# A change to a kernel

A Trainium2 kernel in Tile for eight cores. Each change is traced through the code before it is run; then its result is given, and at the end why.

## The inputs

From the reference program:

~~~python
kernel_name = 'mk_prb_d2_jaxref_r4_605626'
~~~

The reference program's inputs, by name, type and shape, before any split over the cores:

~~~text
L0_attn_x: bfloat16 [2, 2048, 256]
L0_attn_Wq: bfloat16 [256, 256]
L0_attn_bq: bfloat16 [256]
L0_attn_Wk: bfloat16 [256, 256]
L0_attn_bk: bfloat16 [256]
L0_attn_Wv: bfloat16 [256, 256]
L0_attn_bv: bfloat16 [256]
L0_attn_Wo: bfloat16 [256, 256]
L0_attn_bo: bfloat16 [256]
L0_ffn_router_w: bfloat16 [8, 256]
L0_ffn_w1: bfloat16 [8, 256, 512]
L0_ffn_w2: bfloat16 [8, 512, 256]
L1_attn_Wq: bfloat16 [256, 256]
L1_attn_bq: bfloat16 [256]
L1_attn_Wk: bfloat16 [256, 256]
L1_attn_bk: bfloat16 [256]
L1_attn_Wv: bfloat16 [256, 256]
L1_attn_bv: bfloat16 [256]
L1_attn_Wo: bfloat16 [256, 256]
L1_attn_bo: bfloat16 [256]
L1_ffn_Wg: bfloat16 [8, 256]
L1_ffn_W1: bfloat16 [8, 512, 256]
L1_ffn_W2: bfloat16 [8, 256, 512]
L1_ffn_W3: bfloat16 [8, 512, 256]
~~~

## The kernel

This version passes the check below. Parts that the changes do not touch are left out, as marked.

~~~python
import numpy as np
import concourse.bass as bass
import concourse.tile as tile
from concourse import mybir
from concourse.libnrt import PhysicalAddress, get_dma_mask_from_physical, logical_to_physical_core_id
from concourse.kernels.custom_comms.mesh import (
    tile_mesh_allgather_device,
    tile_mesh_alltoall_device,
)
F32, F16, BF16 = mybir.dt.float32, mybir.dt.float16, mybir.dt.bfloat16
ALU, ACT, AX = mybir.AluOpType, mybir.ActivationFunctionType, mybir.AxisListType
ALL8 = ("core_a", "core_b", "hbm")
GROUPS = [list(range(8))]
NE, NT, CAP, KSEL = 8, 4, 64, 512
ROUNDS = 8
EPS = 1e-5
def input_shard_spec():
    return {
        "L0_attn_x": ("core_a", ("core_b", "hbm"), None),
        "L1_ffn_W1": (ALL8, None, None),
        "L1_ffn_W2": (ALL8, None, None),
        "L1_ffn_W3": (ALL8, None, None),
    }
def _consts():
# ... lines 25 to 32 left out
    step = np.tile(np.repeat(r, 9), (128, 1))
    c32 = np.concatenate([blk, hot, offs, doff, step], 1).astype(np.float32)
    freq = 1.0 / 10000.0 ** np.array([0.0, 2.0])
    pos = (np.arange(8)[:, None, None] % 4) * 512 + np.arange(4)[None, None, :] * 128 + p[None, :, None]
# ... lines 37 to 44 left out
def kernel(tc, ins, outs):
# ... lines 46 to 52 left out
    with ExitStack() as st:
        pool = lambda name, bufs, **k: st.enter_context(tc.tile_pool(name=name, bufs=bufs, **k))
        cst = pool("cst", 1)
        wts = pool("wts", 1)
        act = pool("act", 1)
        rot = pool("rot", 3)
        sm = pool("sm", 2)
        psA = pool("psA", 4, space=bass.MemoryType.PSUM)
        psB = pool("psB", 2, space=bass.MemoryType.PSUM)
        psC = pool("psC", 2, space=bass.MemoryType.PSUM)
        def T(p, shape, dt, name, **k):
            return p.tile(shape, dt, name=name, **k)
        def after(inst, prev):
            tc.add_manual_dep(inst.ins, prev.ins.name, mybir.DependencyInfo(mybir.DependencyClass.NoSync, mybir.DependencyReason.DATA))
            return inst
        def preload(func, prev=None):
            inst = s.preload_act_table(func)
            if prev is not None:
                after(inst, prev)
            return inst
# ... lines 73 to 84 left out
        bqkv = T(wts, [128, 768], BF16, "bqkv")
# ... lines 86 to 92 left out
        w1s = T(wts, [128, NE, 2, 512], BF16, "w1s")
# ... lines 94 to 122 left out
        onesb = T(cst, [128, 128], BF16, "onesb")
        identb = T(cst, [128, 128], BF16, "identb")
# ... lines 125 to 132 left out
        epst = T(cst, [128, 1], F32, "epst")
# ... lines 134 to 137 left out
        diag(identt, onest)
        def late_constants():
            g.memset(onesft[:], 1.0)
            diag(identft, onesft)
            diag(trit, onest, ALU.is_gt)
            g.iota(iott[:], pattern=[[1, CAP]], base=0, channel_multiplier=0, allow_small_or_imprecise_dtypes=True)
            g.tensor_copy(out=hotc[:], in_=hot9)
            g.memset(phalf[:], 0.5)
        hotc = T(cst, [128, 9], F16, "hotc")
        ident, tri, ones, iota, identf, onesf = identt[:], trit[:], onest[:], iott[:], identft[:], onesft[:]
        def ln_tiles(src, dst, mv, rstd, i0, n, on_act=()):
            for i in range(i0, i0 + n):
                stats = T(sm, [128, 6], F32, "stats")
                v.bn_stats(out=stats[:], in_=src(i))
                v.bn_aggr(out=mv[:, i, :], in_=stats[:])
            rs = rstd[:, i0 : i0 + n]
            root = s.activation(out=rs, in_=mv[:, i0 : i0 + n, 1], func=ACT.Sqrt, bias=epst[:, 0:1])
            v.reciprocal(out=rs, in_=rs)
            for i in range(i0, i0 + n):
                if i in on_act:
                    nb = T(sm, [128, 1], F32, "nb")
                    v.scalar_tensor_tensor(out=nb[:], in0=mv[:, i, 0:1], scalar=-1.0, in1=rstd[:, i : i + 1], op0=ALU.mult, op1=ALU.mult)
                    s.activation(out=dst[:, i, :], in_=src(i), func=ACT.Identity, scale=rstd[:, i : i + 1], bias=nb[:, 0:1])
                else:
                    v.tensor_scalar(out=dst[:, i, :], in0=src(i), scalar1=mv[:, i, 0:1], scalar2=rstd[:, i : i + 1], op0=ALU.subtract, op1=ALU.mult)
            return root
        def warm(n):
            pw = T(psC, [128, 4, 128], F32, "pw", tag="c")
            for _ in range(n):
                t.matmul(pw[:], lhsT=onesb[:], rhs=onesb[:].unsqueeze(1).to_broadcast([128, 4, 128]), start=True, stop=True)
        def transpose_pair(dst, src, i0, idn, dt, eng):
            pp = T(psC, [128, 2, 256], dt, "pp", tag="c")
            for ii in range(2):
                for k in range(2):
                    t.transpose(pp[:, k, ii * 128 : ii * 128 + 128], src[:, i0 + ii, k * 128 : k * 128 + 128], idn)
            return eng(dst[:, :, i0 * 128 : i0 * 128 + 256], pp[:])
        vcopy = lambda o, i: v.tensor_copy(out=o, in_=i)
        scopy = lambda o, i: s.copy(out=o, in_=i)
        wrg = T(cst, [128, 2, 16], BF16, "wrg")
        xT = T(act, [128, 2, 512], BF16, "xT", tag="xT")
        xn = T(act, [128, NT, 256], F16, "xn")
        xnT = T(act, [128, 2, 512], F16, "xnT")
        mv0 = T(act, [128, NT, 2], F32, "mv0")
        rstd0 = T(act, [128, NT], F32, "rstd0")
        qkv = T(act, [128, NT, 768], F16, "qkv")
        qT = T(act, [128, 2, 512], F16, "qT")
        mine = T(wts, [128, 3, 1024], BF16, "mine")
        share13 = T(wts, [128, 8, 2, 1024], BF16, "share13")
# ... lines 186 to 188 left out
        acc = T(act, [128, NT, 256], F32, "acc")
        bo1 = T(wts, [128, 256], F32, "bo1")
        bqk1 = T(cst, [128, 4], F32, "bqk1")
        wgrep = T(cst, [128, 2, 2, 8, 8, 2], BF16, "wgrep")
# ... lines 193 to 196 left out
        mk0 = T(act, [128, NT, 8], F16, "mk0")
        wr = T(act, [128, NT, 8], F32, "wr")
        f2 = lambda a: a.rearrange("p i e -> p (i e)")
        xg0 = T(act, [128, 2, 8, NT, CAP], F16, "xg0", tag="xg")
        ysc0 = T(act, [128, 4, NT, 256], F16, "ysc0", tag="ysc")
        def new_slots():
            P = T(act, [128, NT, 8, CAP], F16, "P")
            Pw = T(act, [128, NT, 8, CAP], F16, "Pw")
            PT = T(act, [128, NT, 4, 128], F16, "PT")
            return P, Pw, PT
        def positions(mk, windowed):
            pp = T(psC, [128, NT, 8], F32, "ppos", tag="c")
            t.matmul(f2(pp[:]), lhsT=tri, rhs=f2(mk[:]), start=True, stop=not windowed)
            if windowed:
                t.matmul(pp[:, 1::2, :], lhsT=ones, rhs=mk[:, 0::2, :], start=False, stop=True)
            pos = T(act, [128, NT, 8], F16, "pos")
            pos0 = T(sm, [128, NT, 8], F32, "pos0")
            v.tensor_scalar(out=pos0[:], in0=mk[:], scalar1=-1.0, scalar2=1024.0, op0=ALU.add, op1=ALU.mult)
            v.tensor_tensor(out=pos[:], in0=pp[:], in1=pos0[:], op=ALU.add)
            return pos
        def onehot(P, pos, i0, n, eng):
            eng.tensor_tensor(out=P[:, i0 : i0 + n], in0=iota.unsqueeze(1).unsqueeze(1).to_broadcast([128, n, 8, CAP]), in1=pos[:, i0 : i0 + n].unsqueeze(3).to_broadcast([128, n, 8, CAP]), op=ALU.is_equal)
        def weighted(Pw, P, w, i0, n, eng):
            eng.tensor_tensor(out=Pw[:, i0 : i0 + n], in0=P[:, i0 : i0 + n], in1=w[:, i0 : i0 + n].unsqueeze(3).to_broadcast([128, n, 8, CAP]), op=ALU.mult)
        def slots_t(PT, Pw, i0):
            pt_ = T(psC, [128, 2, 4, 128], F16, "ppt1", tag="c")
            for ii in range(2):
                for q in range(4):
                    t.transpose(pt_[:, ii, q, :], Pw[:, i0 + ii, 2 * q : 2 * q + 2, :].rearrange("p e c -> p (e c)"), ident)
            scopy(PT[:, i0 : i0 + 2], pt_[:])
# ... lines 227 to 239 left out
        def project0(i):
            pq = T(psA, [128, 512], F32, "pq", tag="a")
            pv = T(psC, [128, 256], F32, "pv", tag="c")
            for k in range(2):
                t.matmul(pq[:], lhsT=xnT[:, k, i * 128 : i * 128 + 128], rhs=wqkv[:, k, 0:512], start=(k == 0), stop=(k == 1))
            for k in range(2):
                t.matmul(pv[:], lhsT=xnT[:, k, i * 128 : i * 128 + 128], rhs=wqkv[:, k, 512:768], start=(k == 0), stop=(k == 1))
            v.tensor_tensor(out=qkv[:, i, 0:512], in0=pq[:], in1=bqkv[:, 0:512], op=ALU.add)
            v.tensor_tensor(out=qkv[:, i, 512:768], in0=pv[:], in1=bqkv[:, 512:768], op=ALU.add)
            rope(i)
        def router_logits():
            wsum = T(psC, [128, 8], F32, "wsum", tag="c")
            for k in range(2):
                t.matmul(wsum[:], lhsT=onesb[:], rhs=wrg[:, k, 0:8], start=(k == 0), stop=(k == 1))
            wsums = T(sm, [128, 8], F32, "wsums")
            v.tensor_copy(out=wsums[:], in_=wsum[:])
            lgp = T(psC, [128, NT, 8], F32, "lgp", tag="c")
            for i in range(NT):
                for k in range(2):
                    t.matmul(lgp[:, i, :], lhsT=xT[:, k, i * 128 : i * 128 + 128], rhs=wrg[:, k, 0:8], start=(k == 0), stop=(k == 1))
            lg = T(act, [128, NT, 8], F32, "lg")
            mws = T(sm, [128, NT, 8], F32, "mws")
            v.tensor_tensor(out=mws[:], in0=wsums[:].unsqueeze(1).to_broadcast([128, NT, 8]), in1=mv0[:, :, 0:1].to_broadcast([128, NT, 8]), op=ALU.mult)
            v.tensor_tensor(out=lg[:], in0=lgp[:], in1=mws[:], op=ALU.subtract)
            top = T(act, [128, NT, 8], F32, "top")
            for i in range(NT):
                v.max(out=top[:, i, :], in_=lg[:, i, :])
            v.tensor_tensor(out=mk0[:], in0=lg[:], in1=top[:, :, 1:2].to_broadcast([128, NT, 8]), op=ALU.is_ge)
            return lg, top
        def router_weights(lg, top):
            g.tensor_tensor(out=lg[:], in0=lg[:], in1=top[:, :, 0:1].to_broadcast([128, NT, 8]), op=ALU.subtract)
            g.tensor_tensor(out=lg[:], in0=lg[:], in1=rstd0[:].unsqueeze(2).to_broadcast([128, NT, 8]), op=ALU.mult)
            rexp = s.activation(out=lg[:], in_=lg[:], func=ACT.Exp)
            preload(ACT.Sqrt, rexp)
            g.tensor_tensor(out=lg[:], in0=lg[:], in1=mk0[:], op=ALU.mult)
            den = T(sm, [128, NT], F32, "den")
            v.reduce_sum(out=den[:], in_=lg[:], axis=AX.X)
            v.reciprocal(out=den[:], in_=den[:])
            g.tensor_scalar(out=den[:], in0=den[:], scalar1=64.0, scalar2=None, op0=ALU.mult)
            g.tensor_tensor(out=wr[:], in0=lg[:], in1=den[:].unsqueeze(2).to_broadcast([128, NT, 8]), op=ALU.mult)
        def kv_product():
            kvp = T(psC, [128, 2, 128], F32, "kvp", tag="c")
            for h in range(2):
# ... lines 283 to 289 left out
            tile_mesh_allgather_device(tc, kva[:], kvc[:].rearrange("p h j -> p (h j)"), "R p f -> S p R f", replica_groups=GROUPS)
        def own_expert(j):
            pp = T(psB, [128, 1024], BF16, "ppw", tag="b")
            if j < 2:
# ... lines 294 to 300 left out
            s.copy(out=mine[:, j, :], in_=pp[:])
        def share_up():
            tile_mesh_allgather_device(tc, share13[:].rearrange("p r j f -> p r (j f)"), mine[:, 0:2].rearrange("p j f -> p (j f)"), "R p f -> S p R f", replica_groups=GROUPS)
        def share_down():
            tile_mesh_allgather_device(tc, share2[:], mine[:, 2], "R p f -> S p R f", replica_groups=GROUPS)
        def layer1_prep():
            ptb = T(psC, [128, 6], BF16, "ptb", tag="c")
            t.transpose(ptb[:], b1r[:], identb[:6, :6])
            v.tensor_copy(out=bqk1[:], in_=ptb[:, 0:4])
            bvt = T(cst, [128, 2], BF16, "bvt")
            v.tensor_copy(out=bvt[:], in_=ptb[:, 4:6])
            pbo = T(psC, [128, 256], F32, "pbo", tag="c")
            for h in range(2):
                t.matmul(pbo[:], lhsT=bvt[:, h : h + 1].to_broadcast([128, 128]), rhs=wo[:, 1, h, :], start=(h == 0), stop=(h == 1))
            v.tensor_tensor(out=bo1[:], in0=pbo[:], in1=bo2[:, 1, :], op=ALU.add)
            sq = T(sm, [128, 2, 8], F32, "sq")
            g.tensor_tensor(out=sq[:], in0=wrg[:, :, 8:16], in1=wrg[:, :, 8:16], op=ALU.mult)
            pnw = T(psC, [128, 8], F32, "pnw", tag="c")
            for k in range(2):
                t.matmul(pnw[:], lhsT=onesf, rhs=sq[:, k, :], start=(k == 0), stop=(k == 1))
            nw8 = T(sm, [128, 8], F32, "nw8")
            nw = T(sm, [128, 1], F32, "nw")
            v.scalar_tensor_tensor(out=nw8[:], in0=pnw[:], scalar=16.2 * 16.2, in1=pc[:, 24:32], op0=ALU.mult, op1=ALU.mult, accum_out=nw[:])
            g.tensor_tensor(out=nw[:], in0=nw[:], in1=phalf[:], op=ALU.pow)
            v.tensor_scalar(out=steps[:].rearrange("p r q -> p (r q)"), in0=stepc, scalar1=nw[:, 0:1], scalar2=None, op0=ALU.mult)
            v.tensor_scalar(out=doffr[:], in0=doff, scalar1=nw[:, 0:1], scalar2=None, op0=ALU.mult)
            v.tensor_scalar(out=th[:, 0:1], in0=offs[:, 0:1], scalar1=-1.0, scalar2=nw[:, 0:1], op0=ALU.add, op1=ALU.mult)
            g.memset(wgrep[:], 0.0)
            for k in range(2):
                for hv in range(2):
                    g.tensor_copy(out=wgrep[:, k, hv, :, :, hv], in_=wrg[:, k, 8:16].unsqueeze(2).to_broadcast([128, 8, 8]))
        def kv_matrix():
            g.tensor_tensor(out=kva[:], in0=kva[:], in1=pc[:, 16:24].unsqueeze(2).to_broadcast([128, 8, 32]), op=ALU.mult)
            kvs = T(sm, [128, 2, 16], F32, "kvs")
            v.reduce_sum(out=kvs[:], in_=kva[:].rearrange("p r (h j) -> p h j r", h=2), axis=AX.X)
            kvbd = T(sm, [128, 2, 8, 16], BF16, "kvbd")
            for h in range(2):
                g.tensor_tensor(out=kvbd[:, h], in0=kvs[:, h, :].unsqueeze(1).to_broadcast([128, 8, 16]), in1=blk.unsqueeze(2).to_broadcast([128, 8, 16]), op=ALU.mult)
            pm = T(psC, [128, 2, 256], F32, "pm", tag="c")
            for h in range(2):
                t.matmul(pm[:, h, :], lhsT=kvbd[:, h].rearrange("p b j -> p (b j)"), rhs=wo[:, 0, h, :], start=True, stop=True)
            s.activation(out=mm[:], in_=pm[:], func=ACT.Copy, scale=0.25)
        def gather0(i):
            for k in range(2):
                pg = T(psA, [128, 8, CAP], F32, "pg", tag="a")
                t.matmul(pg[:].rearrange("p e c -> p (e c)"), lhsT=xn[:, i, k * 128 : k * 128 + 128], rhs=P0[:, i].rearrange("p e c -> p (e c)"), start=True, stop=True)
                (scopy if k else vcopy)(xg0[:, k, :, i, :], pg[:])
        def up0(e):
            h0 = T(rot, [128, 4, NT * CAP], F16, "h0", bufs=4)
            for m2 in range(2):
# ... lines 351 to 358 left out
            return h0
        def down0(q, hs):
            for i2 in range(2):
                py = T(psB, [128, 2, 256], F32, "py", tag="b")
                for ii in range(2):
                    i = i2 * 2 + ii
                    for m in range(4):
                        for ee in range(2):
                            last = t.matmul(py[ee * 64 : ee * 64 + 64, ii, :], lhsT=hs[ee][:, m, i * CAP : i * CAP + CAP], rhs=w2s[:, 2 * q + ee, m, :], start=(m == 0), stop=(m == 3))
                (vcopy if i2 else scopy)(ysc0[:, q, i2 * 2 : i2 * 2 + 2, :], py[:])
            return last
        with tc.manual_schedule(engines={mybir.EngineType.PE}):
            warm(3)
            for i0 in (0, 2):
                transpose_pair(xT, x, i0, identb[:], BF16, scopy)
            pt = T(psC, [128, 2, 16], BF16, "pt", tag="c")
            for k in range(2):
                t.transpose(pt[:, k, :], rw[:, k * 128 : k * 128 + 128], identb[:16, :16])
            v.tensor_copy(out=wrg[:], in_=pt[:])
            for i0 in (0, 2):
                ln_tiles(lambda i: x[:, i, :], xn, mv0, rstd0, i0, 2)
            warm(2)
            lg, top = router_logits()
            for i0 in (0, 2):
                copied = transpose_pair(xnT, xn, i0, ident, F16, scopy)
            preload(ACT.Exp, copied)
            late_constants()
            project0(0)
            pos = positions(mk0, False)
            P0, Pw0, PT0 = new_slots()
            for i in range(NT):
                onehot(P0, pos, i, 1, v)
            project0(1)
            router_weights(lg, top)
            own_expert(0)
            for i in range(NT):
                gather0(i)
            hs = [up0(0)]
            project0(2)
            hs.append(up0(1))
            project0(3)
            for i0 in (0, 2):
                weighted(Pw0, P0, wr, i0, 2, g)
            for q in range(4):
                nxt = []
                if q < 3:
                    nxt.append(up0(2 * q + 2))
                if q == 0:
                    own_expert(1)
                if q < 3:
                    nxt.append(up0(2 * q + 3))
                if q == 0:
                    kv_product()
                    share_up()
                if q == 1:
                    slots_t(PT0, Pw0, 0)
                if q == 2:
                    slots_t(PT0, Pw0, 2)
                    kv_matrix()
                if q == 3:
                    layer1_prep()
                down0(q, hs)
                hs = nxt
                if q == 0:
                    own_expert(2)
                    for i0 in (0, 2):
                        transpose_pair(qT, qkv, i0, ident, F16, scopy)
            res = []
            for i in range(NT):
                pf = T(psA, [128, 256], F32, "pf0", tag="a")
# ... lines 429 to 432 left out
                for q in range(4):
                    t.matmul(pf[:], lhsT=PT0[:, i, q, :], rhs=ysc0[:, q, i, :], start=False, stop=(q == 3))
                res.append(pf)
            warm(7)
        xn1 = T(act, [128, NT, 256], F16, "xn1")
        x1T = T(act, [128, 2, 512], F16, "x1T", tag="xT")
        mv1 = T(act, [128, NT, 2], F32, "mv1")
        rstd1 = T(act, [128, NT], F32, "rstd1")
        sct = T(act, [128, NT, 8], F32, "sct")
        scs = T(act, [128, 256], F32, "scs")
        sce = T(act, [128, 256], F32, "sce")
        q1T = T(act, [128, 2, 512], F16, "q1T")
        k1T = T(act, [128, 2, 512], F16, "k1T")
        v1 = T(act, [128, NT, 8, 33], F16, "v1")
        prob = T(wts, [128, 4, NT, 2, 64], F16, "prob", tag="w2s")
        PTp = T(wts, [128, 4, NT, 2, 64], F16, "PTp", tag="w1s")
        nmx = T(act, [128, 4, NT, 2], F32, "nmx")
        sc8 = 32.0 ** -0.5
        psl = {}
        def project(j, h, on_act):
            pq = T(psA, [128, 512], F32, "pq1", tag="a")
            for k in range(2):
                t.matmul(pq[:], lhsT=wqkv1[:, k, j * 256 + h * 128 : j * 256 + h * 128 + 128], rhs=x1T[:, k, :], start=(k == 0), stop=(k == 1))
            dst, bias = (q1T, k1T)[j], bqk1[:, j * 2 + h : j * 2 + h + 1]
            if on_act:
                s.activation(out=dst[:, h, :], in_=pq[:], func=ACT.Identity, bias=bias)
            else:
                v.tensor_scalar(out=dst[:, h, :], in0=pq[:], scalar1=bias, scalar2=None, op0=ALU.add)
        def project_v(i2):
            pv = T(psB, [128, 2, 256], F32, "pv1", tag="b")
            for ii in range(2):
                i = i2 * 2 + ii
                for k in range(2):
                    t.matmul(pv[:, ii, :], lhsT=x1T[:, k, i * 128 : i * 128 + 128], rhs=wqkv1[:, k, 512:768], start=(k == 0), stop=(k == 1))
            scopy(v1[:, i2 * 2 : i2 * 2 + 2, :, 0:32], pv[:].rearrange("p i (h d) -> p i h d", d=32))
        def scores(rg):
            ps = psl[rg] = T(psA, [128, NT, 2, 64], F32, "ps", tag="a")
            for i in range(NT):
                for hh in range(2):
                    for b in range(2):
                        tok = slice(i * 128 + b * 64, i * 128 + b * 64 + 64)
                        t.matmul(ps[b * 64 : b * 64 + 64, i, hh, :], lhsT=q1T[rg * 32 : rg * 32 + 32, hh, tok], rhs=k1T[rg * 32 : rg * 32 + 32, hh, tok], start=True, stop=True)
        def exps(rg, half):
            ps, ii = psl[rg], slice(half * 2, half * 2 + 2)
            v.tensor_reduce(out=nmx[:, rg, ii], in_=ps[:, ii], axis=AX.X, op=ALU.max)
            g.tensor_scalar(out=nmx[:, rg, ii], in0=nmx[:, rg, ii], scalar1=-sc8, scalar2=None, op0=ALU.mult)
            for i in (half * 2, half * 2 + 1):
                for hh in range(2):
                    s.activation(out=prob[:, rg, i, hh, :], in_=ps[:, i, hh, :], func=ACT.Exp, scale=sc8, bias=nmx[:, rg, i, hh : hh + 1])
        def prob_t(rg, eng):
            ppt = T(psB, [128, NT, 2, 64], F16, "ppt", tag="b")
            for i in range(NT):
                for hh in range(2):
                    for b in range(2):
                        pr = slice(b * 64, b * 64 + 64)
                        t.transpose(ppt[pr, i, hh, :], prob[pr, rg, i, hh, :], identt[pr, pr])
            eng(PTp[:, rg], ppt[:])
# ... lines 490 to 497 left out
        mm2 = T(sm, [128, 1], F32, "mm2")
        z1 = T(sm, [128, 1], F32, "z1")
        def count(rd):
            c1 = T(sm, [128, 1], F16, "c1")
            v.tensor_scalar(out=junk[:], in0=sce[:], scalar1=th[:, rd : rd + 1], scalar2=32.0, op0=ALU.is_ge, op1=ALU.add, accum_out=c1[:])
            pcnt = T(psC, [128, 9], F32, "pcnt", tag="c")
            t.matmul(pcnt[:], lhsT=c1[:].to_broadcast([128, 128]), rhs=hotc[:], start=True, stop=True)
            g.tensor_tensor(out=steps[:, rd, 8:9], in0=th[:, rd : rd + 1], in1=doffr[:, rd : rd + 1], op=ALU.add)
            return pcnt
        def narrow(rd, pcnt):
            j9 = T(sm, [128, 9], F32, "j9")
            v.scalar_tensor_tensor(out=j9[:], in0=pcnt[:], scalar=float(KSEL + 512), in1=steps[:, rd, :], op0=ALU.is_ge, op1=ALU.mult, accum_out=th[:, rd + 1 : rd + 2])
# ... lines 510 to 533 left out
        def gather(w):
            for k in range(2):
                pg = T(psA, [128, 8 * CAP], F32, "pg", tag="a")
                for i in (2 * w, 2 * w + 1):
                    t.matmul(pg[:], lhsT=xn1[:, i, k * 128 : k * 128 + 128], rhs=P[:, i].rearrange("p e c -> p (e c)"), start=(i == 2 * w), stop=(i == 2 * w + 1))
                (scopy if k else vcopy)(xg[:, w, k].rearrange("p e c -> p (e c)"), pg[:])
# ... lines 540 to 562 left out
            for q in range(4):
                t.matmul(pf[:], lhsT=PT[:, i, q, :], rhs=ysc[:, i // 2, q, :], start=(q == 0), stop=(q == 3))
            v.tensor_tensor(out=fin[:, i, :], in0=pf[:], in1=acc[:, i, :], op=ALU.add)
        with tc.manual_schedule(engines={mybir.EngineType.PE, mybir.EngineType.DVE}):
            for i in range(NT):
                root = ln_tiles(lambda i: res[i][:], xn1, mv1, rstd1, i, 1, (0, 2))
                if i % 2:
                    transpose_pair(x1T, xn1, i - 1, ident, F16, scopy if i == 1 else vcopy)
            preload(ACT.Exp, root)
            psr = T(psC, [128, 256], F32, "psr", tag="c")
            n = 0
            for hv in range(2):
                for k in range(2):
                    t.matmul(psr[:], lhsT=wgrep[:, k, hv].rearrange("p e g h -> p (e g h)"), rhs=x1T[:, k, hv * 256 : hv * 256 + 256], start=(n == 0), stop=(n == 3))
                    n += 1
            v.tensor_copy(out=scs[:], in_=psr[:])
            tile_mesh_alltoall_device(tc, sce[:], scs[:], "R (S q) t -> S (R q) t", {"q": 16}, replica_groups=GROUPS)
            share_down()
            for i in range(NT):
                v.tensor_tensor(out=acc[:, i, :], in0=res[i][:], in1=bo1[:], op=ALU.add)
            project(0, 0, True)
            project(1, 0, True)
            project(0, 1, True)
            project(1, 1, True)
            g.memset(v1[:, :, :, 32:33], 1.0)
            pst = T(psC, [128, NT, 8], F32, "pst", tag="c")
            for i in range(NT):
                for k in range(2):
                    t.matmul(pst[:, i, :], lhsT=x1T[:, k, i * 128 : i * 128 + 128], rhs=wrg[:, k, 8:16], start=(k == 0), stop=(k == 1))
            rounds = count(0)
            v.tensor_reduce(out=mm2[:], in_=sce[:], axis=AX.X, op=ALU.max)
            scores(0)
            narrow(0, rounds)
            for rd in range(1, ROUNDS):
                rounds = count(rd)
                if rd <= 3:
                    scores(rd)
                if rd == 1:
                    pmx = T(psB, [1, 128], F32, "pmx", tag="b")
                    t.transpose(pmx[:], mm2[:], identf)
                    project_v(0)
                if rd == 2:
                    scopy(sct[:], pst[:])
                    project_v(1)
                if rd == 3:
                    v.tensor_reduce(out=mx2[:], in_=pmx[:], axis=AX.X, op=ALU.max)
                if rd == 4:
                    pbc = T(psB, [128, 1], F32, "pbc", tag="b")
                    t.matmul(pbc[:], lhsT=onesf[0:1, :], rhs=mx2[:], start=True, stop=True)
                    s.activation(out=nmax[:, 0:1], in_=pbc[:], func=ACT.Copy, scale=-1.0)
                    s.activation(out=ex[:], in_=sce[:], func=ACT.Exp, bias=nmax[:, 0:1])
                exps((rd - 1) // 2, (rd - 1) % 2)
                narrow(rd, rounds)
            lo = th[:, ROUNDS : ROUNDS + 1]
            tile_mesh_allgather_device(tc, thr[:], lo, "R p f -> S p R f", replica_groups=GROUPS)
            exps(3, 1)
            v.scalar_tensor_tensor(out=junk[:], in0=sce[:], scalar=lo, in1=ex[:], op0=ALU.is_ge, op1=ALU.mult, accum_out=z1[:])
            prob_t(0, vcopy)
            pz = T(psC, [128, 1], F32, "pz", tag="c")
            t.matmul(pz[:], lhsT=onesf, rhs=z1[:], start=True, stop=True)
            v.reciprocal(out=nmax[:, 1:2], in_=pz[:])
            tile_mesh_allgather_device(tc, tl[:], nmax[:], "R p f -> S p R f", replica_groups=GROUPS)
            warm(3)
            v.tensor_tensor(out=mk[:], in0=sct[:], in1=thr[:, :, 0].unsqueeze(1).to_broadcast([128, NT, 8]), op=ALU.is_ge)
            pos = positions(mk, True)
            P, Pw, PT = new_slots()
            onehot(P, pos, 0, 1, v)
            onehot(P, pos, 1, 1, v)
            prob_t(1, vcopy)
            gather(0)
            onehot(P, pos, 2, 1, v)
            onehot(P, pos, 3, 1, v)
            bc = lambda j: tl[:, :, j].unsqueeze(1).to_broadcast([128, NT, 8])
            g.tensor_tensor(out=wt[:], in0=sct[:], in1=bc(0), op=ALU.add)
            g.tensor_scalar(out=wt[:], in0=wt[:], scalar1=0.0, scalar2=None, op0=ALU.min)
            wexp = s.activation(out=wt[:], in_=wt[:], func=ACT.Exp)
            preload(ACT.Silu, wexp)
            g.tensor_tensor(out=wt[:], in0=wt[:], in1=bc(1), op=ALU.mult)
            g.tensor_scalar(out=wt[:], in0=wt[:], scalar1=512.0, scalar2=None, op0=ALU.mult)
            for w in range(2):
                weighted(Pw, P, wt, 2 * w, 2, g)
            prob_t(2, vcopy)
            prob_t(3, vcopy)
            work = [(w, q) for w in range(2) for q in range(4)]
            h1 = pair_up(0, 0)
            gather(1)
            attn_heads(0)
            attn_heads(1)
            for n, (w, q) in enumerate(work):
                nxt = pair_up(*work[n + 1]) if n + 1 < len(work) else None
                if n == 0:
# ... lines 654 to 694 left out
~~~

## The check

Each version is built for the chip and then run in the instruction-level simulator with its race detector on. The run must end, and the outputs must be finite and agree with the reference within bounds. A version can fail by a data race, a semaphore race, a deadlock, NaN or inf, wrong values, a read of memory that it has not written, or a refusal by the build. The simulator fills memory that was never written with NaN and refuses most reads of bytes that still belong to an earlier tile. Tile gives a tile its slot at its first write; tiles of one tag take their slots in the order in which the code first writes them, while other ready work may be reordered; a deadlock over slots is found when the kernel is built.

## Change 1, to the kernel above

~~~diff
--- before.py
+++ after.py
@@ -145,22 +145,19 @@
             g.memset(phalf[:], 0.5)
         hotc = T(cst, [128, 9], F16, "hotc")
         ident, tri, ones, iota, identf, onesf = identt[:], trit[:], onest[:], iott[:], identft[:], onesft[:]
-        def ln_tiles(src, dst, mv, rstd, i0, n, on_act=()):
-            for i in range(i0, i0 + n):
-                stats = T(sm, [128, 6], F32, "stats")
-                v.bn_stats(out=stats[:], in_=src(i))
-                v.bn_aggr(out=mv[:, i, :], in_=stats[:])
-            rs = rstd[:, i0 : i0 + n]
-            root = s.activation(out=rs, in_=mv[:, i0 : i0 + n, 1], func=ACT.Sqrt, bias=epst[:, 0:1])
-            v.reciprocal(out=rs, in_=rs)
-            for i in range(i0, i0 + n):
-                if i in on_act:
-                    nb = T(sm, [128, 1], F32, "nb")
-                    v.scalar_tensor_tensor(out=nb[:], in0=mv[:, i, 0:1], scalar=-1.0, in1=rstd[:, i : i + 1], op0=ALU.mult, op1=ALU.mult)
-                    s.activation(out=dst[:, i, :], in_=src(i), func=ACT.Identity, scale=rstd[:, i : i + 1], bias=nb[:, 0:1])
-                else:
-                    v.tensor_scalar(out=dst[:, i, :], in0=src(i), scalar1=mv[:, i, 0:1], scalar2=rstd[:, i : i + 1], op0=ALU.subtract, op1=ALU.mult)
-            return root
+        def ln_stats(src, mv, rstd, i):
+            stats = T(sm, [128, 6], F32, "stats")
+            v.bn_stats(out=stats[:], in_=src)
+            v.bn_aggr(out=mv[:, i, :], in_=stats[:])
+        def ln_root(mv, rstd, i0, n):
+            return s.activation(out=rstd[:, i0 : i0 + n], in_=mv[:, i0 : i0 + n, 1], func=ACT.Sqrt, bias=epst[:, 0:1])
+        def ln_apply(src, dst, mv, rstd, i, on_act):
+            if on_act:
+                nb = T(sm, [128, 1], F32, "nb")
+                v.scalar_tensor_tensor(out=nb[:], in0=mv[:, i, 0:1], scalar=-1.0, in1=rstd[:, i : i + 1], op0=ALU.mult, op1=ALU.mult)
+                s.activation(out=dst[:, i, :], in_=src, func=ACT.Identity, scale=rstd[:, i : i + 1], bias=nb[:, 0:1])
+            else:
+                v.tensor_scalar(out=dst[:, i, :], in0=src, scalar1=mv[:, i, 0:1], scalar2=rstd[:, i : i + 1], op0=ALU.subtract, op1=ALU.mult)
         def warm(n):
             pw = T(psC, [128, 4, 128], F32, "pw", tag="c")
             for _ in range(n):
@@ -179,7 +176,7 @@
         xnT = T(act, [128, 2, 512], F16, "xnT")
         mv0 = T(act, [128, NT, 2], F32, "mv0")
         rstd0 = T(act, [128, NT], F32, "rstd0")
-        qkv = T(act, [128, NT, 768], F16, "qkv")
+        qkv = T(act, [128, NT, 768], F16, "qkv", tag="qkv")
         qT = T(act, [128, 2, 512], F16, "qT")
         mine = T(wts, [128, 3, 1024], BF16, "mine")
         share13 = T(wts, [128, 8, 2, 1024], BF16, "share13")
@@ -244,39 +241,41 @@
                 t.matmul(pq[:], lhsT=xnT[:, k, i * 128 : i * 128 + 128], rhs=wqkv[:, k, 0:512], start=(k == 0), stop=(k == 1))
             for k in range(2):
                 t.matmul(pv[:], lhsT=xnT[:, k, i * 128 : i * 128 + 128], rhs=wqkv[:, k, 512:768], start=(k == 0), stop=(k == 1))
-            v.tensor_tensor(out=qkv[:, i, 0:512], in0=pq[:], in1=bqkv[:, 0:512], op=ALU.add)
-            v.tensor_tensor(out=qkv[:, i, 512:768], in0=pv[:], in1=bqkv[:, 512:768], op=ALU.add)
-            rope(i)
+            def finish():
+                v.tensor_tensor(out=qkv[:, i, 0:512], in0=pq[:], in1=bqkv[:, 0:512], op=ALU.add)
+                v.tensor_tensor(out=qkv[:, i, 512:768], in0=pv[:], in1=bqkv[:, 512:768], op=ALU.add)
+                rope(i)
+            return finish
         def router_logits():
-            wsum = T(psC, [128, 8], F32, "wsum", tag="c")
-            for k in range(2):
-                t.matmul(wsum[:], lhsT=onesb[:], rhs=wrg[:, k, 0:8], start=(k == 0), stop=(k == 1))
-            wsums = T(sm, [128, 8], F32, "wsums")
-            v.tensor_copy(out=wsums[:], in_=wsum[:])
-            lgp = T(psC, [128, NT, 8], F32, "lgp", tag="c")
+            lgp = T(psC, [128, NT + 1, 8], F32, "lgp", tag="c")
+            for k in range(2):
+                t.matmul(lgp[:, NT, :], lhsT=onesb[:], rhs=wrg[:, k, 0:8], start=(k == 0), stop=(k == 1))
             for i in range(NT):
                 for k in range(2):
                     t.matmul(lgp[:, i, :], lhsT=xT[:, k, i * 128 : i * 128 + 128], rhs=wrg[:, k, 0:8], start=(k == 0), stop=(k == 1))
             lg = T(act, [128, NT, 8], F32, "lg")
+            top = T(act, [128, NT, 8], F32, "top")
+            wsums = T(sm, [128, 8], F32, "wsums")
             mws = T(sm, [128, NT, 8], F32, "mws")
+            v.tensor_copy(out=wsums[:], in_=lgp[:, NT, :])
             v.tensor_tensor(out=mws[:], in0=wsums[:].unsqueeze(1).to_broadcast([128, NT, 8]), in1=mv0[:, :, 0:1].to_broadcast([128, NT, 8]), op=ALU.mult)
-            v.tensor_tensor(out=lg[:], in0=lgp[:], in1=mws[:], op=ALU.subtract)
-            top = T(act, [128, NT, 8], F32, "top")
+            v.tensor_tensor(out=lg[:], in0=lgp[:, 0:NT, :], in1=mws[:], op=ALU.subtract)
             for i in range(NT):
                 v.max(out=top[:, i, :], in_=lg[:, i, :])
             v.tensor_tensor(out=mk0[:], in0=lg[:], in1=top[:, :, 1:2].to_broadcast([128, NT, 8]), op=ALU.is_ge)
             return lg, top
-        def router_weights(lg, top):
+        def router_exp(lg, top):
             g.tensor_tensor(out=lg[:], in0=lg[:], in1=top[:, :, 0:1].to_broadcast([128, NT, 8]), op=ALU.subtract)
             g.tensor_tensor(out=lg[:], in0=lg[:], in1=rstd0[:].unsqueeze(2).to_broadcast([128, NT, 8]), op=ALU.mult)
             rexp = s.activation(out=lg[:], in_=lg[:], func=ACT.Exp)
             preload(ACT.Sqrt, rexp)
-            g.tensor_tensor(out=lg[:], in0=lg[:], in1=mk0[:], op=ALU.mult)
+        def router_weights(lg):
+            v.tensor_tensor(out=lg[:], in0=lg[:], in1=mk0[:], op=ALU.mult)
             den = T(sm, [128, NT], F32, "den")
             v.reduce_sum(out=den[:], in_=lg[:], axis=AX.X)
             v.reciprocal(out=den[:], in_=den[:])
-            g.tensor_scalar(out=den[:], in0=den[:], scalar1=64.0, scalar2=None, op0=ALU.mult)
-            g.tensor_tensor(out=wr[:], in0=lg[:], in1=den[:].unsqueeze(2).to_broadcast([128, NT, 8]), op=ALU.mult)
+            v.tensor_scalar(out=den[:], in0=den[:], scalar1=64.0, scalar2=None, op0=ALU.mult)
+            v.tensor_tensor(out=wr[:], in0=lg[:], in1=den[:].unsqueeze(2).to_broadcast([128, NT, 8]), op=ALU.mult)
         def kv_product():
             kvp = T(psC, [128, 2, 128], F32, "kvp", tag="c")
             for h in range(2):
@@ -303,39 +302,42 @@
             tile_mesh_allgather_device(tc, share13[:].rearrange("p r j f -> p r (j f)"), mine[:, 0:2].rearrange("p j f -> p (j f)"), "R p f -> S p R f", replica_groups=GROUPS)
         def share_down():
             tile_mesh_allgather_device(tc, share2[:], mine[:, 2], "R p f -> S p R f", replica_groups=GROUPS)
-        def layer1_prep():
+        bvt = T(cst, [128, 2], BF16, "bvt")
+        sq = T(sm, [128, 2, 8], F32, "sq")
+        nw = T(sm, [128, 1], F32, "nw")
+        def layer1_biases():
             ptb = T(psC, [128, 6], BF16, "ptb", tag="c")
             t.transpose(ptb[:], b1r[:], identb[:6, :6])
             v.tensor_copy(out=bqk1[:], in_=ptb[:, 0:4])
-            bvt = T(cst, [128, 2], BF16, "bvt")
             v.tensor_copy(out=bvt[:], in_=ptb[:, 4:6])
+            g.tensor_tensor(out=sq[:], in0=wrg[:, :, 8:16], in1=wrg[:, :, 8:16], op=ALU.mult)
+            g.memset(wgrep[:], 0.0)
+            for k in range(2):
+                for hv in range(2):
+                    g.tensor_copy(out=wgrep[:, k, hv, :, :, hv], in_=wrg[:, k, 8:16].unsqueeze(2).to_broadcast([128, 8, 8]))
+        def layer1_prep():
             pbo = T(psC, [128, 256], F32, "pbo", tag="c")
             for h in range(2):
                 t.matmul(pbo[:], lhsT=bvt[:, h : h + 1].to_broadcast([128, 128]), rhs=wo[:, 1, h, :], start=(h == 0), stop=(h == 1))
             v.tensor_tensor(out=bo1[:], in0=pbo[:], in1=bo2[:, 1, :], op=ALU.add)
-            sq = T(sm, [128, 2, 8], F32, "sq")
-            g.tensor_tensor(out=sq[:], in0=wrg[:, :, 8:16], in1=wrg[:, :, 8:16], op=ALU.mult)
             pnw = T(psC, [128, 8], F32, "pnw", tag="c")
             for k in range(2):
                 t.matmul(pnw[:], lhsT=onesf, rhs=sq[:, k, :], start=(k == 0), stop=(k == 1))
             nw8 = T(sm, [128, 8], F32, "nw8")
-            nw = T(sm, [128, 1], F32, "nw")
             v.scalar_tensor_tensor(out=nw8[:], in0=pnw[:], scalar=16.2 * 16.2, in1=pc[:, 24:32], op0=ALU.mult, op1=ALU.mult, accum_out=nw[:])
             g.tensor_tensor(out=nw[:], in0=nw[:], in1=phalf[:], op=ALU.pow)
+        def search_grid():
             v.tensor_scalar(out=steps[:].rearrange("p r q -> p (r q)"), in0=stepc, scalar1=nw[:, 0:1], scalar2=None, op0=ALU.mult)
             v.tensor_scalar(out=doffr[:], in0=doff, scalar1=nw[:, 0:1], scalar2=None, op0=ALU.mult)
             v.tensor_scalar(out=th[:, 0:1], in0=offs[:, 0:1], scalar1=-1.0, scalar2=nw[:, 0:1], op0=ALU.add, op1=ALU.mult)
-            g.memset(wgrep[:], 0.0)
-            for k in range(2):
-                for hv in range(2):
-                    g.tensor_copy(out=wgrep[:, k, hv, :, :, hv], in_=wrg[:, k, 8:16].unsqueeze(2).to_broadcast([128, 8, 8]))
+        kvbd = T(sm, [128, 2, 8, 16], BF16, "kvbd")
         def kv_matrix():
             g.tensor_tensor(out=kva[:], in0=kva[:], in1=pc[:, 16:24].unsqueeze(2).to_broadcast([128, 8, 32]), op=ALU.mult)
             kvs = T(sm, [128, 2, 16], F32, "kvs")
             v.reduce_sum(out=kvs[:], in_=kva[:].rearrange("p r (h j) -> p h j r", h=2), axis=AX.X)
-            kvbd = T(sm, [128, 2, 8, 16], BF16, "kvbd")
             for h in range(2):
                 g.tensor_tensor(out=kvbd[:, h], in0=kvs[:, h, :].unsqueeze(1).to_broadcast([128, 8, 16]), in1=blk.unsqueeze(2).to_broadcast([128, 8, 16]), op=ALU.mult)
+        def kv_out():
             pm = T(psC, [128, 2, 256], F32, "pm", tag="c")
             for h in range(2):
                 t.matmul(pm[:, h, :], lhsT=kvbd[:, h].rearrange("p b j -> p (b j)"), rhs=wo[:, 0, h, :], start=True, stop=True)
@@ -344,7 +346,7 @@
             for k in range(2):
                 pg = T(psA, [128, 8, CAP], F32, "pg", tag="a")
                 t.matmul(pg[:].rearrange("p e c -> p (e c)"), lhsT=xn[:, i, k * 128 : k * 128 + 128], rhs=P0[:, i].rearrange("p e c -> p (e c)"), start=True, stop=True)
-                (scopy if k else vcopy)(xg0[:, k, :, i, :], pg[:])
+                (vcopy if (k, i) in ((0, 2), (0, 3)) else scopy)(xg0[:, k, :, i, :], pg[:])
         def up0(e):
             h0 = T(rot, [128, 4, NT * CAP], F16, "h0", bufs=4)
             for m2 in range(2):
@@ -367,62 +369,81 @@
                             last = t.matmul(py[ee * 64 : ee * 64 + 64, ii, :], lhsT=hs[ee][:, m, i * CAP : i * CAP + CAP], rhs=w2s[:, 2 * q + ee, m, :], start=(m == 0), stop=(m == 3))
                 (vcopy if i2 else scopy)(ysc0[:, q, i2 * 2 : i2 * 2 + 2, :], py[:])
             return last
-        with tc.manual_schedule(engines={mybir.EngineType.PE}):
-            warm(3)
-            for i0 in (0, 2):
-                transpose_pair(xT, x, i0, identb[:], BF16, scopy)
-            pt = T(psC, [128, 2, 16], BF16, "pt", tag="c")
+        ordered = {mybir.EngineType.PE, mybir.EngineType.DVE, mybir.EngineType.Activation}
+        with tc.manual_schedule(engines=ordered):
+            warm(2)
+            late_constants()
+            for i in (0, 1):
+                ln_stats(x[:, i, :], mv0, rstd0, i)
+            transpose_pair(xT, x, 0, identb[:], BF16, scopy)
+            ln_root(mv0, rstd0, 0, 2)
+            transpose_pair(xT, x, 2, identb[:], BF16, scopy)
+            for i in (2, 3):
+                ln_stats(x[:, i, :], mv0, rstd0, i)
+            ln_root(mv0, rstd0, 2, 2)
+            pt = T(psB, [128, 2, 16], BF16, "pt", tag="b")
             for k in range(2):
                 t.transpose(pt[:, k, :], rw[:, k * 128 : k * 128 + 128], identb[:16, :16])
             v.tensor_copy(out=wrg[:], in_=pt[:])
-            for i0 in (0, 2):
-                ln_tiles(lambda i: x[:, i, :], xn, mv0, rstd0, i0, 2)
-            warm(2)
+            v.reciprocal(out=rstd0[:, 0:2], in_=rstd0[:, 0:2])
+            for i in (0, 1):
+                ln_apply(x[:, i, :], xn, mv0, rstd0, i, False)
+            warm(1)
             lg, top = router_logits()
+            v.reciprocal(out=rstd0[:, 2:4], in_=rstd0[:, 2:4])
+            pos = positions(mk0, False)
+            for i in (2, 3):
+                ln_apply(x[:, i, :], xn, mv0, rstd0, i, False)
+            P0, Pw0, PT0 = new_slots()
             for i0 in (0, 2):
                 copied = transpose_pair(xnT, xn, i0, ident, F16, scopy)
             preload(ACT.Exp, copied)
-            late_constants()
-            project0(0)
-            pos = positions(mk0, False)
-            P0, Pw0, PT0 = new_slots()
-            for i in range(NT):
-                onehot(P0, pos, i, 1, v)
-            project0(1)
-            router_weights(lg, top)
+            warm(1)
+            onehot(P0, pos, 0, 1, v)
+            for i in range(NT):
+                if i + 1 < NT:
+                    onehot(P0, pos, i + 1, 1, v)
+                gather0(i)
             own_expert(0)
-            for i in range(NT):
-                gather0(i)
             hs = [up0(0)]
-            project0(2)
+            fp = project0(0)
+            router_exp(lg, top)
+            fp()
             hs.append(up0(1))
-            project0(3)
+            fp = project0(1)
+            fp()
+            fp = project0(2)
+            fp()
+            router_weights(lg)
             for i0 in (0, 2):
                 weighted(Pw0, P0, wr, i0, 2, g)
-            for q in range(4):
-                nxt = []
-                if q < 3:
-                    nxt.append(up0(2 * q + 2))
-                if q == 0:
-                    own_expert(1)
-                if q < 3:
-                    nxt.append(up0(2 * q + 3))
-                if q == 0:
-                    kv_product()
-                    share_up()
-                if q == 1:
-                    slots_t(PT0, Pw0, 0)
-                if q == 2:
-                    slots_t(PT0, Pw0, 2)
-                    kv_matrix()
-                if q == 3:
-                    layer1_prep()
-                down0(q, hs)
-                hs = nxt
-                if q == 0:
-                    own_expert(2)
-                    for i0 in (0, 2):
-                        transpose_pair(qT, qkv, i0, ident, F16, scopy)
+            nxt = [up0(2)]
+            fp = project0(3)
+            fp()
+            own_expert(1)
+            down0(0, hs)
+            nxt.append(up0(3))
+            hs = nxt
+            kv_product()
+            share_up()
+            layer1_biases()
+            nxt = [up0(4)]
+            own_expert(2)
+            slots_t(PT0, Pw0, 0)
+            down0(1, hs)
+            nxt.append(up0(5))
+            hs = nxt
+            for i0 in (0, 2):
+                transpose_pair(qT, qkv, i0, ident, F16, scopy)
+            layer1_prep()
+            kv_matrix()
+            nxt = [up0(6)]
+            slots_t(PT0, Pw0, 2)
+            down0(2, hs)
+            kv_out()
+            search_grid()
+            nxt.append(up0(7))
+            down0(3, nxt)
             res = []
             for i in range(NT):
                 pf = T(psA, [128, 256], F32, "pf0", tag="a")
@@ -433,7 +454,7 @@
                 for q in range(4):
                     t.matmul(pf[:], lhsT=PT0[:, i, q, :], rhs=ysc0[:, q, i, :], start=False, stop=(q == 3))
                 res.append(pf)
-            warm(7)
+            warm(5)
         xn1 = T(act, [128, NT, 256], F16, "xn1")
         x1T = T(act, [128, 2, 512], F16, "x1T", tag="xT")
         mv1 = T(act, [128, NT, 2], F32, "mv1")
@@ -445,7 +466,7 @@
         k1T = T(act, [128, 2, 512], F16, "k1T")
         v1 = T(act, [128, NT, 8, 33], F16, "v1")
         prob = T(wts, [128, 4, NT, 2, 64], F16, "prob", tag="w2s")
-        PTp = T(wts, [128, 4, NT, 2, 64], F16, "PTp", tag="w1s")
+        PTp = T(act, [128, 4, NT, 2, 64], F16, "PTp", tag="qkv")
         nmx = T(act, [128, 4, NT, 2], F32, "nmx")
         sc8 = 32.0 ** -0.5
         psl = {}
@@ -472,13 +493,13 @@
                     for b in range(2):
                         tok = slice(i * 128 + b * 64, i * 128 + b * 64 + 64)
                         t.matmul(ps[b * 64 : b * 64 + 64, i, hh, :], lhsT=q1T[rg * 32 : rg * 32 + 32, hh, tok], rhs=k1T[rg * 32 : rg * 32 + 32, hh, tok], start=True, stop=True)
-        def exps(rg, half):
-            ps, ii = psl[rg], slice(half * 2, half * 2 + 2)
-            v.tensor_reduce(out=nmx[:, rg, ii], in_=ps[:, ii], axis=AX.X, op=ALU.max)
-            g.tensor_scalar(out=nmx[:, rg, ii], in0=nmx[:, rg, ii], scalar1=-sc8, scalar2=None, op0=ALU.mult)
-            for i in (half * 2, half * 2 + 1):
+        def row_max(rg):
+            v.tensor_reduce(out=nmx[:, rg], in_=psl[rg][:], axis=AX.X, op=ALU.max)
+            g.tensor_scalar(out=nmx[:, rg], in0=nmx[:, rg], scalar1=-sc8, scalar2=None, op0=ALU.mult)
+        def exps(rg):
+            for i in range(NT):
                 for hh in range(2):
-                    s.activation(out=prob[:, rg, i, hh, :], in_=ps[:, i, hh, :], func=ACT.Exp, scale=sc8, bias=nmx[:, rg, i, hh : hh + 1])
+                    s.activation(out=prob[:, rg, i, hh, :], in_=psl[rg][:, i, hh, :], func=ACT.Exp, scale=sc8, bias=nmx[:, rg, i, hh : hh + 1])
         def prob_t(rg, eng):
             ppt = T(psB, [128, NT, 2, 64], F16, "ppt", tag="b")
             for i in range(NT):
@@ -563,75 +584,100 @@
             for q in range(4):
                 t.matmul(pf[:], lhsT=PT[:, i, q, :], rhs=ysc[:, i // 2, q, :], start=(q == 0), stop=(q == 3))
             v.tensor_tensor(out=fin[:, i, :], in0=pf[:], in1=acc[:, i, :], op=ALU.add)
-        with tc.manual_schedule(engines={mybir.EngineType.PE, mybir.EngineType.DVE}):
-            for i in range(NT):
-                root = ln_tiles(lambda i: res[i][:], xn1, mv1, rstd1, i, 1, (0, 2))
-                if i % 2:
-                    transpose_pair(x1T, xn1, i - 1, ident, F16, scopy if i == 1 else vcopy)
+        with tc.manual_schedule(engines=ordered):
+            def normalize(i, on_act):
+                v.reciprocal(out=rstd1[:, i : i + 1], in_=rstd1[:, i : i + 1])
+                ln_apply(res[i][:], xn1, mv1, rstd1, i, on_act)
+            def residual(i):
+                v.tensor_tensor(out=acc[:, i, :], in0=res[i][:], in1=bo1[:], op=ALU.add)
+            psr = T(psC, [128, 256], F32, "psr", tag="c")
+            def gate(hv):
+                for k in range(2):
+                    t.matmul(psr[:], lhsT=wgrep[:, k, hv].rearrange("p e g h -> p (e g h)"), rhs=x1T[:, k, hv * 256 : hv * 256 + 256], start=(hv + k == 0), stop=(hv + k == 2))
+            for i in range(NT):
+                ln_stats(res[i][:], mv1, rstd1, i)
+                root = ln_root(mv1, rstd1, i, 1)
+                if i:
+                    normalize(i - 1, i != 2)
+                if i == 2:
+                    transpose_pair(x1T, xn1, 0, ident, F16, scopy)
+                    gate(0)
+                    residual(0)
+            normalize(3, False)
+            transpose_pair(x1T, xn1, 2, ident, F16, vcopy)
             preload(ACT.Exp, root)
-            psr = T(psC, [128, 256], F32, "psr", tag="c")
-            n = 0
-            for hv in range(2):
-                for k in range(2):
-                    t.matmul(psr[:], lhsT=wgrep[:, k, hv].rearrange("p e g h -> p (e g h)"), rhs=x1T[:, k, hv * 256 : hv * 256 + 256], start=(n == 0), stop=(n == 3))
-                    n += 1
+            gate(1)
             v.tensor_copy(out=scs[:], in_=psr[:])
             tile_mesh_alltoall_device(tc, sce[:], scs[:], "R (S q) t -> S (R q) t", {"q": 16}, replica_groups=GROUPS)
             share_down()
-            for i in range(NT):
-                v.tensor_tensor(out=acc[:, i, :], in0=res[i][:], in1=bo1[:], op=ALU.add)
+            for i in (1, 2, 3):
+                residual(i)
             project(0, 0, True)
             project(1, 0, True)
+            g.memset(v1[:, :, :, 32:33], 1.0)
+            rounds = count(0)
+            v.tensor_reduce(out=mm2[:], in_=sce[:], axis=AX.X, op=ALU.max)
             project(0, 1, True)
-            project(1, 1, True)
-            g.memset(v1[:, :, :, 32:33], 1.0)
+            project(1, 1, False)
             pst = T(psC, [128, NT, 8], F32, "pst", tag="c")
             for i in range(NT):
                 for k in range(2):
                     t.matmul(pst[:, i, :], lhsT=x1T[:, k, i * 128 : i * 128 + 128], rhs=wrg[:, k, 8:16], start=(k == 0), stop=(k == 1))
-            rounds = count(0)
-            v.tensor_reduce(out=mm2[:], in_=sce[:], axis=AX.X, op=ALU.max)
-            scores(0)
+            scopy(sct[:], pst[:])
             narrow(0, rounds)
             for rd in range(1, ROUNDS):
                 rounds = count(rd)
-                if rd <= 3:
-                    scores(rd)
                 if rd == 1:
+                    scores(0)
                     pmx = T(psB, [1, 128], F32, "pmx", tag="b")
                     t.transpose(pmx[:], mm2[:], identf)
+                    scores(1)
+                if rd == 2:
+                    scores(2)
+                    row_max(0)
+                    scores(3)
+                    exps(0)
+                if rd == 3:
+                    row_max(1)
                     project_v(0)
-                if rd == 2:
-                    scopy(sct[:], pst[:])
-                    project_v(1)
-                if rd == 3:
+                    exps(1)
                     v.tensor_reduce(out=mx2[:], in_=pmx[:], axis=AX.X, op=ALU.max)
                 if rd == 4:
+                    project_v(1)
+                    row_max(2)
                     pbc = T(psB, [128, 1], F32, "pbc", tag="b")
                     t.matmul(pbc[:], lhsT=onesf[0:1, :], rhs=mx2[:], start=True, stop=True)
                     s.activation(out=nmax[:, 0:1], in_=pbc[:], func=ACT.Copy, scale=-1.0)
                     s.activation(out=ex[:], in_=sce[:], func=ACT.Exp, bias=nmax[:, 0:1])
-                exps((rd - 1) // 2, (rd - 1) % 2)
+                    exps(2)
+                if rd == 5:
+                    row_max(3)
+                    exps(3)
+                    warm(1)
+                if rd == 6:
+                    prob_t(0, vcopy)
+                    warm(1)
+                if rd == 7:
+                    prob_t(1, vcopy)
+                    warm(1)
                 narrow(rd, rounds)
             lo = th[:, ROUNDS : ROUNDS + 1]
             tile_mesh_allgather_device(tc, thr[:], lo, "R p f -> S p R f", replica_groups=GROUPS)
-            exps(3, 1)
             v.scalar_tensor_tensor(out=junk[:], in0=sce[:], scalar=lo, in1=ex[:], op0=ALU.is_ge, op1=ALU.mult, accum_out=z1[:])
-            prob_t(0, vcopy)
+            prob_t(2, vcopy)
             pz = T(psC, [128, 1], F32, "pz", tag="c")
             t.matmul(pz[:], lhsT=onesf, rhs=z1[:], start=True, stop=True)
             v.reciprocal(out=nmax[:, 1:2], in_=pz[:])
             tile_mesh_allgather_device(tc, tl[:], nmax[:], "R p f -> S p R f", replica_groups=GROUPS)
-            warm(3)
+            prob_t(3, vcopy)
+            attn_heads(0)
             v.tensor_tensor(out=mk[:], in0=sct[:], in1=thr[:, :, 0].unsqueeze(1).to_broadcast([128, NT, 8]), op=ALU.is_ge)
             pos = positions(mk, True)
             P, Pw, PT = new_slots()
             onehot(P, pos, 0, 1, v)
             onehot(P, pos, 1, 1, v)
-            prob_t(1, vcopy)
+            attn_heads(1)
             gather(0)
-            onehot(P, pos, 2, 1, v)
-            onehot(P, pos, 3, 1, v)
             bc = lambda j: tl[:, :, j].unsqueeze(1).to_broadcast([128, NT, 8])
             g.tensor_tensor(out=wt[:], in0=sct[:], in1=bc(0), op=ALU.add)
             g.tensor_scalar(out=wt[:], in0=wt[:], scalar1=0.0, scalar2=None, op0=ALU.min)
@@ -641,13 +687,11 @@
             g.tensor_scalar(out=wt[:], in0=wt[:], scalar1=512.0, scalar2=None, op0=ALU.mult)
             for w in range(2):
                 weighted(Pw, P, wt, 2 * w, 2, g)
-            prob_t(2, vcopy)
-            prob_t(3, vcopy)
+            onehot(P, pos, 2, 1, v)
+            onehot(P, pos, 3, 1, v)
             work = [(w, q) for w in range(2) for q in range(4)]
             h1 = pair_up(0, 0)
             gather(1)
-            attn_heads(0)
-            attn_heads(1)
             for n, (w, q) in enumerate(work):
                 nxt = pair_up(*work[n + 1]) if n + 1 < len(work) else None
                 if n == 0:
~~~

### Trace

1. The hunks in order:
 - `ln_tiles` is split into `ln_stats`, `ln_root` and `ln_apply`; the reciprocal moves to the callers.
 - `qkv` gets tag "qkv" in `act`.
 - `project0` returns `finish()`, which holds the two bias adds and `rope`.
 - `router_logits` puts the weight sum in row NT of one PSUM tile `lgp`, [128, 5, 8] F32 (160 B).
 - `router_weights` is split; its last products move from `g` to `v`.
 - `layer1_prep` is split into `layer1_biases`, `layer1_prep` and `search_grid`; `kv_out` is split off from `kv_matrix`.
 - `gather0` changes its copy engines.
 - The first scheduled block is reordered, now with DVE and Activation in program order too.
 - `PTp` moves from `wts`/"w1s" to `act`/"qkv".
 - `exps` takes all four tiles, and `row_max` is new.
 - The second block moves the gate matmuls, projections, scores, `prob_t`, `attn_heads`, and `onehot` for i = 2, 3.

2. Layer norm, first block. Is `rstd0` inverted before use? `ln_root(mv0, rstd0, 0, 2)` writes the roots, `v.reciprocal(out=rstd0[:, 0:2], ...)` follows, then `ln_apply` for 0 and 1. For 2 and 3 the reciprocal stands after `router_logits` and before their `ln_apply`. `router_exp` reads all four later. Each column is inverted once.

3. Second layer norm. With i = 0: stats and root. With i = 1: stats and root of 1, then `normalize(0, True)`. With i = 2: `normalize(1, False)`, then the transposes of `xn1` 0 and 1. With i = 3: `normalize(2, True)`. After the loop comes `normalize(3, False)`, then the transposes of 2 and 3. Every transposed row is written earlier in the code.

4. Accumulation flags. `gate(hv)` has start at hv + k == 0, which is only (0, 0), and stop at 2, which is only (1, 1). `psr` is [128, 256] F32, 1024 B, in its own bank; between the gates only `pp` takes the other "c" slot, and two live tiles have two slots. In `lgp`, each row's group runs to its end before the next start, so clearing the bank's written-bits, which the Trainium skill's PSUM page describes, breaks no open sum.

5. Expert pipeline. `hs` = [up 0, up 1], used by `down0(0, hs)`; then [2, 3] for q = 1, [4, 5] for q = 2, and `down0(3, nxt)` gets [6, 7]. At most two `h0` tiles live when one more is first written, against `bufs=4`. The indices agree with `2 * q + ee`.

6. Projection. `fp()` runs after each `project0(i)`, with no "c" or "a" tile printed between for i = 0 (`router_exp` has only Pool and Activation work). `kv_product` and the `qT` transposes come after `project0(3)` and its `fp()`. `rope` is left out.

7. Prep names. `sq` and `bvt` are written in `layer1_biases` before `layer1_prep` reads them; `nw` is written by `accum_out` and the `pow` before `search_grid`; `kvbd` is written in `kv_matrix` before `kv_out`. `wgrep` is filled long before `gate(0)`. These close.

8. Slot order in the second block. psA: four `pf0` tiles are held by `res`. `residual(0)` sits in the i = 2 trip and `residual(1..3)` before `project(0, 0, True)`, so all releases precede the first `pq1`. Then four `pq1`, then `ps` 0 to 3. psB: `pmx` at rd 1, `pv1` at rd 3 while `pmx` is live, `mx2` reads `pmx` at rd 3, then `pv1` and `pbc` at rd 4. Never more than two are live. psC: `pcnt` of round 0 and `pst`; `scopy(sct[:], pst[:])` releases the latter before `count(1)`. No cycle is seen.

9. `PTp` in the "qkv" slot: 4·4·2·64·2 = 4096 B inside qkv's 4·768·2 = 6144 B. The printed reads of `qkv` (the `qT` transposes) come before the second block. All four `prob_t` calls now stand before `attn_heads(0)`.

10. Scores: `row_max(rg)` follows `scores(rg)` for 0 to 3 (rounds 2, 3, 4, 5), and `exps(rg)` follows `row_max(rg)`. `v1` columns 0:32 are filled in rounds 3 and 4. No read precedes its write.

11. The slot matrices near the end. The code now writes `onehot(P, pos, 0, 1, v)` and `onehot(P, pos, 1, 1, v)`, then `attn_heads(1)`, `gather(0)`, the `wt` chain, and
 `for w in range(2): weighted(Pw, P, wt, 2 * w, 2, g)`,
 and only after that `onehot(P, pos, 2, 1, v)` and `onehot(P, pos, 3, 1, v)`. Which rows does each trip read? For w = 0, i0 = 0, n = 2: `P[:, 0:2]`, both written. For w = 1, i0 = 2, n = 2: `P[:, 2:4]`. Before the change all four one-hots stood above this loop.

12. Does anything else fill `P[:, 2:4]` first? `new_slots()` makes a fresh tile named "P" in `act`, whose `bufs` is 1. `onehot` is the only printed writer, and only rows 0 and 1 have been written. Per partition P is 4·8·64·2 = 4096 B; rows 2 and 3 are bytes 2048 to 4095, which last held `P0`, the layer-0 tile of the same tag.

13. Could the scheduler rescue this by running `onehot` 2 and 3 first? Dependencies are recorded as the code traces accesses. The Pool read comes first, so the later DVE writes are write-after-read against it and must wait for it. DVE is moreover in program order here. The read therefore happens before the write on every schedule, and the wait chain fixes the wrong order rather than leaving a race.

14. What is read? Bytes of the new P that it never wrote, still carrying P0's contents. The simulator refuses such a read; were it let through, rows 2 and 3 of `Pw` would be built from layer 0's routing. `gather(1)` itself reads `P[:, 2:4]` after the one-hots and is in order.

15. Remaining operands: `v.tensor_scalar` and `v.tensor_tensor` on SBUF for the router weights are legal, and no Pool instruction gained a PSUM operand: `row_max` has its `g` step on `nmx` in SBUF. `attn_heads`, `up0` and `own_expert` are left out, so their slot use is not judged.

16. Weighing. No build refusal, slot cycle or unordered access shows in the printed lines. The one fault is certain on every schedule: the second `weighted` trip reads `P[:, 2:4]` before its writers. The forecast is a refused read of bytes not written under that tile, ahead of any comparison of values.

Verdict before the run: it reads memory that it has not written, or goes out of bounds (chance of passing: 3 in 100).

### Result

The version read memory that it had not written, or went out of bounds.

~~~text
concourse.bass_interp.WorkerFailure: Worker process crashed during simulation: 3 (exit code 1), 4 (exit code 1), 5 (exit code 1), 6 (exit code 1), 7 (exit code 1), 8 (exit code 1)
Worker 3 raised RuntimeError: Attempt to read data for sbuf tensor P_1299 (id: 171) accessed memory that's potentially conflicting with
- P_298 (line 64, id: 69)
(The other workers' errors are in this exception's `raised`, and on stderr.)
~~~

## Trying a fix

Steps 11 to 14 found this fault. `P_1299` is the second-layer `P`, `P_298` the `P0` of step 12; worker 3's refused read is that of `weighted` at w = 1. Both late one-hots must precede the loop; no other printed read has this slip.

~~~diff
--- before.py
+++ after.py
@@ -686,8 +686,8 @@
             g.tensor_tensor(out=wt[:], in0=wt[:], in1=bc(1), op=ALU.mult)
             g.tensor_scalar(out=wt[:], in0=wt[:], scalar1=512.0, scalar2=None, op0=ALU.mult)
+            onehot(P, pos, 2, 1, v)
+            onehot(P, pos, 3, 1, v)
             for w in range(2):
                 weighted(Pw, P, wt, 2 * w, 2, g)
-            onehot(P, pos, 2, 1, v)
-            onehot(P, pos, 3, 1, v)
             work = [(w, q) for w in range(2) for q in range(4)]
             h1 = pair_up(0, 0)
~~~

Rows 2 and 3 of `P` are now written before the Pool reads them, so the second trip gains an ordinary wait on DVE. DVE keeps its own order, since nothing printed stands there between the loop and the one-hots, and no tile is added. The first fault stopped the run before the outputs were compared, so a slip in the left-out `attn_heads` or `pair_up` may still show. Chance of passing: 88 in 100.

The patched version passed the check.

The run confirms that the two one-hots were the only obstacle to this check; the patched version was not run on a chip. The patch cures the fault. DVE's printed sequence is unchanged, and the second Pool trip gains only the wait that its data needs, so the change's other moves stay. By the code, directly after `gather(0)`, where they stood before the change, would also do; that placing was not run with the other moves.

## Why change 1 failed

Rule, from the stated check: the simulator refuses most reads of bytes that still belong to an earlier tile, the Pool read here among them. Tile takes dependencies in the order the code writes them, so a later-written one-hot waits for the Pool read. Before the change all four one-hots stood above the loop. A chip would be harmed too: by the code, rows 2 and 3 of `Pw` would be formed from layer 0's routing with layer 1's weights. That effect was not run on a chip.

The trace in hindsight. The forecast of the trace was right. Step 11 decided it, and steps 12 to 14, which hold, carried it to the refused read. Steps 6, 9 and 15 rest partly on `rope`, `attn_heads`, `up0` and `own_expert`, which are left out wholly or in part. The patched version, which differs only in the order of the two one-hots and the loop, settles the slot-order, naming and operand doubts of steps 5 to 10 and 15 for the simulator.

To carry over. When calls that fill slices of a tile are moved, list for every later reader which slices it takes, and check that each slice's writer still stands above it in the code, since Tile orders a read before a later-written write.
